# A change to a kernel

A Trainium2 kernel in Tile for eight cores. Each change is traced through the code before it is run; then its result is given, and at the end why.

## The inputs

From the reference program:

~~~python
kernel_name = 'mk_xattn_ffn_d1_seqx_r4_d2e700'
~~~

The reference program's inputs, by name, type and shape, before any split over the cores:

~~~text
x: bfloat16 [4, 512, 256]
ctx_1024: bfloat16 [4, 64, 256]
L0_xattn_Wq: bfloat16 [256, 256]
L0_xattn_bq: bfloat16 [256]
L0_xattn_Wk: bfloat16 [256, 256]
L0_xattn_bk: bfloat16 [256]
L0_xattn_Wv: bfloat16 [256, 256]
L0_xattn_bv: bfloat16 [256]
L0_xattn_We: bfloat16 [256, 256]
L0_xattn_be: bfloat16 [256]
L0_ffn_router_w: bfloat16 [256, 8]
L0_ffn_router_b: bfloat16 [8]
L0_ffn_expert_up: bfloat16 [8, 1024, 256]
L0_ffn_expert_down: bfloat16 [8, 256, 1024]
~~~

## The kernel

This version passes the check below.

~~~python
import contextlib
from concourse import mybir
from concourse import bass
from concourse.libnrt import PhysicalAddress, get_dma_mask_from_physical, logical_to_physical_core_id
ACT = mybir.ActivationFunctionType
ALU = mybir.AluOpType
AX = mybir.AxisListType
ET = mybir.EngineType
BF = mybir.dt.bfloat16
F32 = mybir.dt.float32
I32 = mybir.dt.int32
U32 = mybir.dt.uint32
def input_shard_spec():
    return {
        "x": (("core_a", "core_b"), "hbm", None),
        "ctx_1024": (("core_a", "core_b"), None, None),
        "L0_ffn_expert_up": (None, ("core_a", "core_b", "hbm"), None),
        "L0_ffn_expert_down": ("hbm", None, ("core_a", "core_b")),
    }
def kernel(tc, ins, outs):
    nc = tc.nc
    x = ins["x"]
    ctx = ins["ctx_1024"]
    pre = "L0_xattn_"
    out = outs[0]
    NE = 8
    with contextlib.ExitStack() as es:
        cp = es.enter_context(tc.sbuf_pool(name="consts", bufs=1))
        wp = es.enter_context(tc.sbuf_pool(name="weights", bufs=1))
        sp = es.enter_context(tc.sbuf_pool(name="work", bufs=1))
        hp = es.enter_context(tc.sbuf_pool(name="hid", bufs=5))
        pS = es.enter_context(tc.psum_pool(name="pS", bufs=2))
        pO = es.enter_context(tc.psum_pool(name="pO", bufs=1))
        pB = es.enter_context(tc.psum_pool(name="pB", bufs=2))
        es.enter_context(tc.manual_schedule(engines={ET.PE, ET.Activation, ET.DVE, ET.Pool, ET.SP}))
        def ps_s(shape, dt, name):
            return pS.tile(shape, dt, name=name, tag="s")
        def ps_o(i, shape, dt, name):
            return pO.tile(shape, dt, name=name, tag=f"o{i}")
        def ps_b(shape, dt, name):
            return pB.tile(shape, dt, name=name, tag="b")
        xt = sp.tile([128, 2, 256], BF, name="xt")
        ctx_sb = sp.tile([64, 256], BF, name="ctx_sb")
        wq = wp.tile([128, 2, 256], BF, name="wq")
        wk = wp.tile([128, 2, 256], BF, name="wk")
        wv = wp.tile([128, 2, 256], BF, name="wv")
        we = wp.tile([128, 2, 256], BF, name="we")
        rw = wp.tile([128, 2, 8], BF, name="rw")
        bia = cp.tile([128, 4, 256], BF, name="bia")
        rbb = cp.tile([128, 8], BF, name="rbb")
        def wview(n):
            return ins[n][:, :].rearrange("(k p) d -> p k d", p=128)
        nc.vector.memset(bia[:, 0:2], 0.0)
        nc.vector.memset(bia[:, 2:4], 0.0)
        def rview(n):
            return ins[n][:].rearrange("(o d) -> o d", o=1)
        def bview(n, w):
            return ins[n][:].rearrange("(o d) -> o d", o=1).to_broadcast([128, w])
        up_nat = wp.tile([128, NE, 256], BF, name="up_nat")
        dn_nat = wp.tile([128, 2, 4, 256], BF, name="dn_nat")
        nc.sync.dma_start(out=xt[:], in_=x[0].rearrange("(t p) d -> p t d", p=128))
        nc.scalar.dma_start(out=ctx_sb[:], in_=ctx[0])
        nc.scalar.preload_act_table_set("natural_log_exp_and_others")
        nc.sync.dma_start(out=wq[:], in_=wview(pre + "Wq"))
        nc.scalar.dma_start(out=wk[:], in_=wview(pre + "Wk"))
        nc.sync.dma_start(out=bia[0:1, 0, :], in_=rview(pre + "bq"))
        nc.scalar.dma_start(out=bia[0:1, 1, :], in_=rview(pre + "bk"))
        nc.sync.dma_start(out=up_nat[:], in_=ins["L0_ffn_expert_up"][:, :, :].rearrange("e f d -> f e d"))
        nc.sync.dma_start(out=wv[:], in_=wview(pre + "Wv"))
        nc.sync.dma_start(out=bia[0:1, 2, :], in_=rview(pre + "bv"))
        for k in range(2):
            nc.sync.dma_start(out=dn_nat[:, k], in_=ins["L0_ffn_expert_down"][:, k * 128:(k + 1) * 128, :].rearrange("e p f -> p e f"))
        nc.sync.dma_start(out=rw[:], in_=ins["L0_ffn_router_w"][:, :].rearrange("(k p) e -> p k e", p=128))
        nc.sync.dma_start(out=rbb[:], in_=bview("L0_ffn_router_b", 8))
        nc.sync.dma_start(out=we[:], in_=wview(pre + "We"))
        nc.sync.dma_start(out=bia[0:1, 3, :], in_=rview(pre + "be"))
        ident = cp.tile([128, 128], BF, name="ident")
        tri = cp.tile([128, 128], BF, name="tri")
        ones = cp.tile([128, 128], BF, name="ones")
        zer = cp.tile([128, 512], BF, name="zer")
        mask = cp.tile([128, 8, 64], BF, name="mask")
        sel = cp.tile([128, 4, 2, 64], BF, name="sel")
        iota256 = cp.tile([128, 256], BF, name="iota256")
        iota512 = cp.tile([128, 512], mybir.dt.int16, name="iota512")
        outTs = sp.tile([128, 2, 768], BF, name="outTs")
        o7 = sp.tile([128, 2, 256], BF, name="o7")
        iota8 = cp.tile([128, 4, 2], F32, name="iota8")
        eps = cp.tile([128, 1], F32, name="eps")
        zero8 = cp.tile([128, 8], F32, name="zero8")
        vbd = sp.tile([128, 8, 2, 17], BF, name="vbd")
        negm = sp.tile([128, 2, 2, 128], BF, name="negm")
        nc.vector.memset(eps[:], 1e-5)
        nc.vector.memset(vbd[:], 0.0)
        nc.vector.memset(vbd[0:64, :, 0, 16:17], 1.0)
        nc.vector.memset(vbd[64:128, :, 1, 16:17], 1.0)
        nc.vector.memset(negm[:], 0.0)
        nc.vector.memset(zero8[:], 0.0)
        nc.gpsimd.memset(ones[:], 1.0)
        nc.gpsimd.affine_select(out=ident[:], in_=ones[:], compare_op=ALU.is_equal, fill=0.0, base=0, pattern=[[-1, 128]], channel_multiplier=1)
        nc.gpsimd.memset(mask[:], 0.25)
        nc.gpsimd.affine_select(out=mask[:], in_=mask[:], compare_op=ALU.is_ge, fill=0.0, base=0, pattern=[[-16, 8], [0, 64]], channel_multiplier=1)
        nc.gpsimd.affine_select(out=mask[:], in_=mask[:], compare_op=ALU.is_ge, fill=0.0, base=15, pattern=[[16, 8], [0, 64]], channel_multiplier=-1)
        every = sp.tile([128, 2, 8, 256], BF, name="every")
        up_own = [wp.tile([128, 2, 2, 128], BF, name=f"up_own{g}") for g in range(4)]
        dn_own = [wp.tile([128, 2, 256], BF, name=f"dn_own{g}") for g in range(4)]
        up_all = [wp.tile([128, 8, 512], BF, name=f"up_all{g}") for g in range(4)]
        dn_all = [wp.tile([128, 8, 512], BF, name=f"dn_all{g}") for g in range(4)]
        cc = es.enter_context(tc.collective(
            replica_groups=[list(range(8))], sems=10,
            shared_outs=[t_[:] for t_ in up_all] + [t_[:] for t_ in dn_all] + [every[:]]))
        sem_i = [0]
        def bcast(dst, src):
            cs = cc.sems[sem_i[0]]
            sem_i[0] += 1
            inc = cc.remote_dma_broadcast_einops(dst, src, remote_sem=cs, repeat="R p f -> S p R f")
            cc.wait_inc(cs, inc, acquire=[dst])
        w_ps = {}
        def up_tp(g, pool=ps_s):
            tp = pool([128, 2, 2, 128], BF, f"tp_up{g}")
            for k in range(2):
                for e in range(2):
                    nc.tensor.transpose(tp[:, k, e, :], up_nat[:, g + 4 * e, k * 128:(k + 1) * 128], ident[:])
            w_ps["u", g] = tp
        def up_send(g, ev=nc.scalar.copy):
            ev(up_own[g][:], w_ps["u", g][:])
            bcast(up_all[g][:], up_own[g][:].rearrange("p k e f -> p (k e f)"))
        def dn_tp(g, pool=ps_s):
            tp = pool([128, 2, 256], BF, f"tp_dn{g}")
            for fh in range(2):
                for k in range(2):
                    nc.tensor.transpose(tp[:, fh, k * 128:(k + 1) * 128], dn_nat[:, k, g, fh * 128:(fh + 1) * 128], ident[:])
            w_ps["d", g] = tp
        def dn_send(g, ev=nc.scalar.copy):
            ev(dn_own[g][:], w_ps["d", g][:])
            bcast(dn_all[g][:], dn_own[g][:].rearrange("p h d -> p (h d)"))
        def up_w(e, k, f):
            return up_all[e // 2][:, f, (k * 2 + e % 2) * 128:(k * 2 + e % 2 + 1) * 128]
        def dn_w(e, f, d):
            o_ = (f % 2) * 256 + d * 128
            return dn_all[e // 2][:, (f // 2) * 2 + e % 2, o_:o_ + 128]
        warm_ps = ps_o(1, [128, 512], F32, "warm")
        def warm(n):
            for r in range(n):
                nc.tensor.matmul(warm_ps[:, 0:128], ones[:], ones[:], start=True, stop=True)
        warm(22)
        xn = sp.tile([128, 2, 256], BF, name="xn")
        xnT = sp.tile([128, 2, 2, 128], BF, name="xnT")
        qT = sp.tile([128, 2, 2, 128], BF, name="qT")
        st1 = sp.tile([128, 2, 6], F32, name="st1")
        mv1 = sp.tile([128, 2, 2], F32, name="mv1")
        rs1 = sp.tile([128, 2], F32, name="rs1")
        for t in range(2):
            nc.vector.bn_stats(out=st1[:, t, :], in_=xt[:, t, :])
            nc.vector.bn_aggr(out=mv1[:, t, :], in_=st1[:, t, :])
            nc.scalar.activation(rs1[:, t:t + 1], mv1[:, t, 1:2], ACT.Ln, bias=eps[:])
            nc.scalar.activation(rs1[:, t:t + 1], rs1[:, t:t + 1], ACT.Exp, scale=-0.5)
        for t in range(2):
            nc.vector.tensor_scalar(out=xn[:, t, :], in0=xt[:, t, :], scalar1=mv1[:, t, 0:1], scalar2=rs1[:, t:t + 1], op0=ALU.subtract, op1=ALU.mult)
        nc.gpsimd.memset(sel[:], 1.0)
        nc.gpsimd.affine_select(out=sel[:], in_=sel[:], compare_op=ALU.is_equal, fill=0.0, base=0, pattern=[[-2, 4], [-1, 2], [0, 64]], channel_multiplier=1)
        nc.gpsimd.affine_select(out=tri[:], in_=ones[:], compare_op=ALU.is_ge, fill=0.0, base=0, pattern=[[1, 128]], channel_multiplier=-1)
        nc.gpsimd.iota(iota8[:], pattern=[[1, 4], [4, 2]], base=0, channel_multiplier=0, allow_small_or_imprecise_dtypes=True)
        nc.gpsimd.iota(iota256[:], pattern=[[1, 256]], base=1, channel_multiplier=0, allow_small_or_imprecise_dtypes=True)
        ctxT = sp.tile([128, 2, 2, 64], BF, name="ctxT")
        tpc = ps_s([128, 2, 64], BF, "tp_ctx")
        for k in range(2):
            nc.tensor.transpose(tpc[:, k, :], ctx_sb[:, k * 128:(k + 1) * 128], ident[0:64, 0:64])
        nc.scalar.copy(ctxT[:], tpc[:].unsqueeze(2).to_broadcast([128, 2, 2, 64]))
        warm(9)
        for t in range(2):
            tp = ps_b([128, 2, 128], BF, "tp_x")
            for k in range(2):
                nc.tensor.transpose(tp[:, k, :], xn[:, t, k * 128:(k + 1) * 128], ident[:])
            nc.scalar.copy(xnT[:, t], tp[:])
            if t == 0:
                kps = ps_s([128, 2, 64], F32, "kps")
                for m in range(2):
                    for k in range(2):
                        nc.tensor.matmul(kps[:, m, :], wk[:, k, m * 128:(m + 1) * 128], ctxT[:, k, 0, :], start=(m == 0 and k == 0), stop=False, skip_group_check=True)
        qps = [ps_o(t, [128, 2, 128], F32, f"qps{t}") for t in range(2)]
        def q_main(t):
            for m in range(2):
                for k in range(2):
                    nc.tensor.matmul(qps[t][:, m, :], wq[:, k, m * 128:(m + 1) * 128], xnT[:, t, k, :], start=(m == 0 and k == 0), stop=False, skip_group_check=True)
        q_main(0)
        for m in range(2):
            nc.tensor.matmul(kps[:, m, :], bia[:, 1, m * 128:(m + 1) * 128], ones[:, 0:64], start=False, stop=True, skip_group_check=True)
        ksb = sp.tile([128, 2, 64], BF, name="ksb")
        nc.vector.tensor_copy(out=ksb[:], in_=kps[:])
        kbd = [sp.tile([128, 8, 64], BF, name=f"kbd{m}") for m in range(2)]
        for m in range(2):
            nc.vector.tensor_tensor(out=kbd[m][:], in0=ksb[:, m, :].unsqueeze(1).to_broadcast([128, 8, 64]), in1=mask[:], op=ALU.mult)
        for t in range(2):
            if t == 1:
                q_main(1)
            for m in range(2):
                nc.tensor.matmul(qps[t][:, m, :], bia[:, 0, m * 128:(m + 1) * 128], ones[:, 0:128], start=False, stop=True, skip_group_check=True)
            nc.scalar.copy(qT[:, :, t, :], qps[t][:])
        nmT = sp.tile([128, 2, 256], BF, name="nmT")
        STs = []
        def scores(g, t):
            S = ps_s([128, 8, 64], F32, f"S{g}{t}") if g == 0 else ps_o(t, [128, 8, 64], F32, f"S{g}{t}")
            nc.tensor.matmul(S[:].rearrange("p h s -> p (h s)"), qT[:, g, t, :], kbd[g][:].rearrange("p h s -> p (h s)"), start=True, stop=True)
            nc.vector.tensor_reduce(out=negm[:, t, g, 0:8], in_=S[:], axis=AX.X, op=ALU.max, negate=True)
        def st_first(g):
            ST = ps_b([128, 4, 256], F32, f"ST{g}")
            for jj in range(4):
                nc.tensor.matmul(ST[:, jj, :], kbd[g][:, 2 * jj:2 * jj + 2, :].rearrange("p h s -> p (h s)"),
                                 qT[:, g].rearrange("p t n -> p (t n)"), start=(jj % 2 == 0), stop=False, skip_group_check=True)
            STs.append(ST)
        def nm_transpose(g):
            tp = ps_s([128, 2, 128], BF, f"tp_m{g}")
            for t in range(2):
                nc.tensor.transpose(tp[:, t, :], negm[:, t, g, :], ident[:])
            if g == 0:
                nc.scalar.copy(nmT[:, g, :], tp[:].rearrange("p t n -> p (t n)"))
            else:
                nc.vector.tensor_copy(out=nmT[:, g, :], in_=tp[:].rearrange("p t n -> p (t n)"))
        eT = sp.tile([128, 8, 256], BF, name="eT")
        def st_second(g):
            for jj in range(4):
                nc.tensor.matmul(STs[g][:, jj, :], sel[:, jj].rearrange("p c s -> p (c s)"), nmT[:, g, :],
                                 start=False, stop=True, skip_group_check=True)
        def st_exp(g):
            for hf in range(2):
                nc.scalar.activation(eT[:, g * 4 + hf * 2:g * 4 + hf * 2 + 2, :], STs[g][:, hf * 2:hf * 2 + 2, :], ACT.Exp)
        scores(0, 0)
        up_tp(0, ps_b)
        up_send(0)
        scores(0, 1)
        scores(1, 0)
        scores(1, 1)
        vps = ps_b([128, 256], F32, "vps")
        for k in range(2):
            nc.tensor.matmul(vps[:], ctxT[:, k].rearrange("p c s -> p (c s)"), wv[:, k, :], start=(k == 0), stop=False)
        nc.tensor.matmul(vps[:], ones[:], bia[:, 2, :], start=False, stop=True)
        for c in range(2):
            nc.scalar.copy(vbd[c * 64:(c + 1) * 64, :, c, 0:16],
                           vps[c * 64:(c + 1) * 64, :].rearrange("p (j c d) -> p j c d", c=2, d=16)[:, :, c, :])
        st_first(0)
        nm_transpose(0)
        dn_tp(0)
        st_second(0)
        dn_send(0)
        st_exp(0)
        st_first(1)
        nc.gpsimd.iota(iota512[:], pattern=[[1, 512]], base=0, channel_multiplier=0, allow_small_or_imprecise_dtypes=True)
        nc.gpsimd.memset(zer[:], 0.0)
        nc.gpsimd.memset(outTs[:, :, 0:512], 0.0)
        nc.gpsimd.memset(o7[:], 0.0)
        nm_transpose(1)
        csum = ps_s([128, 8], F32, "csum")
        for k in range(2):
            nc.tensor.matmul(csum[:], ones[:], rw[:, k, :], start=(k == 0), stop=(k == 1))
        rwc = sp.tile([128, 2, 8], F32, name="rwc")
        rwh = sp.tile([128, 2, 8], BF, name="rwh")
        rwl = sp.tile([128, 2, 8], BF, name="rwl")
        nc.vector.scalar_tensor_tensor(out=rwc[:], in0=csum[:].unsqueeze(1).to_broadcast([128, 2, 8]), scalar=-1.0 / 256.0, in1=rw[:], op0=ALU.mult, op1=ALU.add)
        nc.vector.tensor_copy(out=rwh[:], in_=rwc[:])
        nc.vector.tensor_tensor(out=rwl[:], in0=rwc[:], in1=rwh[:], op=ALU.subtract)
        st_second(1)
        st_exp(1)
        x2l = sp.tile([128, 256], BF, name="x2l")
        x2 = sp.tile([128, 2, 256], F32, name="x2")
        x2b = sp.tile([128, 2, 256], BF, name="x2b")
        xn2 = sp.tile([128, 2, 256], BF, name="xn2")
        x2T = sp.tile([128, 2, 2, 128], BF, name="x2T")
        oTs = sp.tile([128, 2, 2, 128], BF, name="oTs")
        def attn_av(g):
            ops = ps_o(g, [128, 2, 4, 2, 17], F32, f"ops{g}")
            for t in range(2):
                for jj in range(4):
                    j = g * 4 + jj
                    nc.tensor.matmul(ops[:, t, jj].rearrange("p c d -> p (c d)"), eT[:, j, t * 128:(t + 1) * 128],
                                     vbd[:, j].rearrange("p c d -> p (c d)"), start=(t == 0 and jj == 0), stop=True, skip_group_check=True)
            rc = sp.tile([128, 16], F32, name=f"rc{g}")
            o = sp.tile([128, 16, 16], BF, name=f"o{g}")
            opv = ops.rearrange("p t j c d -> p (t j c) d")
            nc.vector.reciprocal(rc[:], opv[:, :, 16])
            nc.vector.tensor_tensor(out=o[:], in0=opv[:, :, 0:16], in1=rc[:].unsqueeze(2).to_broadcast([128, 16, 16]), op=ALU.mult)
            return o
        def attn_ot(g, tp, o):
            for t in range(2):
                nc.tensor.transpose(tp[:, t, :], o[:, t * 8:(t + 1) * 8, :].rearrange("p h d -> p (h d)"), ident[:])
            nc.vector.tensor_copy(out=oTs[:, g], in_=tp[:])
        def attn_we(g):
            for t in range(2):
                nc.tensor.matmul(aps[t][:], oTs[:, g, t, :], we[:, g, :], start=False, stop=(g == 1), skip_group_check=True)
        o_0 = attn_av(0)
        up_tp(1)
        aps = [None, None]
        for t in range(2):
            aps[t] = ps_b([128, 256], F32, f"aps{t}")
        attn_ot(0, ps_s([128, 2, 128], BF, "tp_o0"), o_0)
        up_send(1, nc.vector.tensor_copy)
        for t in range(2):
            nc.tensor.matmul(aps[t][:], ident[:], xt[:, t, :], start=True, stop=False, skip_group_check=True)
            nc.tensor.matmul(aps[t][:], ones[:], bia[:, 3, :], start=False, stop=False, skip_group_check=True)
        attn_we(0)
        o_1 = attn_av(1)
        dn_tp(1)
        dn_send(1)
        up_tp(2)
        up_send(2)
        attn_ot(1, ps_o(0, [128, 2, 128], BF, "tp_o1"), o_1)
        attn_we(1)
        oT_ps = [None, None]
        def zero_oT(i):
            oT_ps[i] = ps_o(i, [128, 2, 256], F32, f"oT_ps{i}")
            nc.tensor.matmul(oT_ps[i][:].rearrange("p d n -> p (d n)"), zer[:, 0:128], zer[:], start=True, stop=True)
        def rezero(i, n):
            for r in range(n):
                nc.tensor.matmul(oT_ps[i][:, r % 2, :], zer[:, 0:128], zer[:, 0:256], start=True, stop=True)
        st2 = sp.tile([128, 2, 6], F32, name="st2")
        mv2 = sp.tile([128, 2, 2], F32, name="mv2")
        rs2 = sp.tile([128, 2], F32, name="rs2")
        zero_oT(1)
        rezero(1, 2)
        nc.vector.bn_stats(out=st2[:, 0, :], in_=aps[0][:])
        nc.scalar.copy(x2b[:, 1, :], aps[1][:])
        nc.scalar.copy(x2b[:, 0, :], aps[0][:])
        nc.vector.bn_aggr(out=mv2[:, 0, :], in_=st2[:, 0, :])
        nc.vector.bn_stats(out=st2[:, 1, :], in_=aps[1][:])
        nc.vector.bn_aggr(out=mv2[:, 1, :], in_=st2[:, 1, :])
        for t in range(2):
            nc.scalar.activation(rs2[:, t:t + 1], mv2[:, t, 1:2], ACT.Ln, bias=eps[:])
            nc.scalar.activation(rs2[:, t:t + 1], rs2[:, t:t + 1], ACT.Exp, scale=-0.5)
        for t in (1, 0):
            tp = ps_s([128, 2, 128], BF, "tp_x2")
            for k in range(2):
                nc.tensor.transpose(tp[:, k, :], x2b[:, t, k * 128:(k + 1) * 128], ident[:])
            nc.vector.tensor_copy(out=x2T[:, t], in_=tp[:])
        for t in range(2):
            nc.scalar.copy(x2[:, t, :], aps[t][:])
        nc.gpsimd.tensor_tensor(out=x2l[:], in0=x2[:, 1, :], in1=x2b[:, 1, :], op=ALU.subtract)
        def make_xn2(t):
            nc.vector.tensor_scalar(out=xn2[:, t, :], in0=x2b[:, t, :], scalar1=mv2[:, t, 0:1], scalar2=rs2[:, t:t + 1], op0=ALU.subtract, op1=ALU.mult)
        make_xn2(0)
        rezero(1, 4)
        lps = ps_s([128, 2, 8], F32, "lps")
        for t in range(2):
            for k in range(2):
                for w_ in (rwh, rwl):
                    nc.tensor.matmul(lps[:, t, :], x2T[:, t, k, :], w_[:, k, :], start=(t == 0 and k == 0 and w_ is rwh), stop=(k == 1 and w_ is rwl), skip_group_check=True)
        lg = sp.tile([128, 2, 8], F32, name="lg")
        for t in range(2):
            nc.vector.scalar_tensor_tensor(out=lg[:, t, :], in0=lps[:, t, :], scalar=rs2[:, t:t + 1], in1=rbb[:], op0=ALU.mult, op1=ALU.add)
        mx = sp.tile([128, 2, 8], F32, name="mx")
        mi = sp.tile([128, 2, 8], U32, name="mi")
        for t in range(2):
            nc.vector.max(out=mx[:, t, :], in_=lg[:, t, :])
        for t in range(2):
            nc.vector.max_index(out=mi[:, t, :], in_max=mx[:, t, :], in_values=lg[:, t, :])
        nmx = sp.tile([128, 2], F32, name="nmx")
        nc.vector.tensor_scalar(out=nmx[:], in0=mx[:, :, 0], scalar1=-1.0, scalar2=None, op0=ALU.mult)
        rezero(1, 8)
        oh = sp.tile([128, 2, 2, 8], F32, name="oh")
        nc.vector.tensor_tensor(out=oh[:].rearrange("p t k e -> p t k e"),
                                in0=iota8[:].rearrange("p l h -> p (l h)").unsqueeze(1).unsqueeze(1).to_broadcast([128, 2, 2, 8]),
                                in1=mi[:, :, 0:2].unsqueeze(3).to_broadcast([128, 2, 2, 8]), op=ALU.is_equal)
        M = sp.tile([128, 2, 8], BF, name="M")
        nc.vector.tensor_tensor(out=M[:], in0=oh[:, :, 0, :], in1=oh[:, :, 1, :], op=ALU.add)
        make_xn2(1)
        ex = sp.tile([128, 2, 8], F32, name="ex")
        for t in range(2):
            nc.scalar.activation(ex[:, t, :], mx[:, t, :], ACT.Exp, bias=nmx[:, t:t + 1])
        nc.scalar.preload_act_table(ACT.Gelu)
        rps = ps_s([128, 3, 8], F32, "rps")
        nc.tensor.matmul(rps[:, 2, :], ones[:], M[:, 0, :], start=True, stop=False, skip_group_check=True)
        nc.tensor.matmul(rps[:, 2, :], ones[:], M[:, 1, :], start=False, stop=True, skip_group_check=True)
        nc.tensor.matmul(rps[:, 0, :], tri[:], M[:, 0, :], start=False, stop=True, skip_group_check=True)
        nc.tensor.matmul(rps[:, 1, :], tri[:], M[:, 1, :], start=False, stop=False, skip_group_check=True)
        nc.tensor.matmul(rps[:, 1, :], ones[:], M[:, 0, :], start=False, stop=True, skip_group_check=True)
        ci = sp.tile([128, 16], I32, name="ci")
        cnt, ofi = ci[:, 0:8], ci[:, 8:16]
        nc.vector.tensor_scalar(out=cnt, in0=rps[:, 2, :], scalar1=1.0, scalar2=None, op0=ALU.max)
        rk = sp.tile([128, 2, 8], F32, name="rk")
        nc.vector.tensor_tensor(out=rk[:], in0=rps[:, 0:2, :], in1=M[:], op=ALU.mult)
        P = sp.tile([128, 2, NE, 256], BF, name="P")
        tp_w = ps_o(0, [128, 2, 512], BF, "tp_w")
        dn_tp(2, lambda *a: tp_w[:, 0].rearrange("p (a b) -> p a b", a=2))
        up_tp(3, lambda *a: tp_w[:, 1].rearrange("p (a b c) -> p a b c", a=2, b=2))
        rezero(1, 2)
        def build_P(e, ts=(0, 1)):
            for t in ts:
                nc.vector.tensor_scalar(out=P[:, t, e, :], in0=iota256[:], scalar1=rk[:, t, e:e + 1], scalar2=None, op0=ALU.is_equal)
        build_P(0)
        why = "counts are at least 1 and at most 256 by construction"
        _, cnt_pe = nc.values_load_multi_w_load_instructions(ci[0:1, 0:8], engines=[ET.PE], min_val=1, max_val=256, skip_runtime_bounds_check_because=why)
        _, cnt_ac = nc.values_load_multi_w_load_instructions(ci[0:1, 0:8], engines=[ET.Activation], min_val=1, max_val=256, skip_runtime_bounds_check_because=why)
        incl = sp.tile([128, 8], F32, name="incl")
        offs = sp.tile([128, 8], F32, name="offs")
        cf = sp.tile([128, 8], F32, name="cf")
        dn_send(2, nc.vector.tensor_copy)
        nc.vector.tensor_copy(out=cf[:], in_=rps[:, 2, :])
        build_P(1)
        nc.vector.tensor_tensor_scan(out=incl[:], data0=cf[:], data1=zero8[:], initial=0.0, op0=ALU.add, op1=ALU.add)
        build_P(2)
        nc.vector.tensor_tensor(out=offs[:], in0=incl[:], in1=cf[:], op=ALU.subtract)
        nc.vector.memset(offs[:, NE - 1:NE], 512.0)
        sm = sp.tile([128, 2], F32, name="sm")
        wt = sp.tile([128, 2, 2], F32, name="wt")
        nc.vector.tensor_reduce(out=sm[:], in_=ex[:], axis=AX.X, op=ALU.add)
        nc.vector.tensor_copy(out=ofi, in_=offs[:])
        build_P(3, (0,))
        nc.vector.reciprocal(sm[:], sm[:])
        posm = sp.tile([128, 2, 8], F32, name="posm")
        nc.vector.scalar_tensor_tensor(out=posm[:], in0=rk[:], scalar=-1.0, in1=offs[:].unsqueeze(1).to_broadcast([128, 2, 8]), op0=ALU.add, op1=ALU.add)
        nc.vector.tensor_tensor(out=wt[:], in0=ex[:, :, 0:2], in1=sm[:].unsqueeze(2).to_broadcast([128, 2, 2]), op=ALU.mult)
        build_P(3, (1,))
        pos = sp.tile([128, 2, 2], F32, name="pos")
        pj = sp.tile([128, 2, 2, 8], F32, name="pj")
        nc.vector.tensor_tensor(out=pj[:], in0=oh[:], in1=posm[:].unsqueeze(2).to_broadcast([128, 2, 2, 8]), op=ALU.mult)
        build_P(4, (0,))
        nc.vector.tensor_reduce(out=pos[:], in_=pj[:], axis=AX.X, op=ALU.add)
        w7k = sp.tile([128, 2, 2], F32, name="w7k")
        w7 = sp.tile([128, 2], F32, name="w7")
        nc.vector.tensor_tensor(out=w7k[:], in0=wt[:], in1=oh[:, :, :, NE - 1], op=ALU.mult)
        build_P(4, (1,))
        nc.vector.tensor_reduce(out=w7[:], in_=w7k[:], axis=AX.X, op=ALU.add)
        why = why_off = "offsets are partial sums of counts that total 512"
        _, off_dv = nc.values_load_multi_w_load_instructions(ci[0:1, 8:16], engines=[ET.DVE], min_val=0, max_val=512, skip_runtime_bounds_check_because=why)
        off_ac = []
        dv7 = nc.vector.shape_register(0)
        def load_cnt_dv():
            _, cnt_dv = nc.values_load_multi_w_load_instructions(ci[0:1, 7:8], engines=[ET.DVE], min_val=1, max_val=256, skip_runtime_bounds_check_because="counts are at least 1 and at most 256 by construction")
            nc.vector.move_shape([dv7], [[(1, cnt_dv[0]), (256, 2)]])
        def load_off_ac():
            off_ac.extend(nc.values_load_multi_w_load_instructions(ci[0:1, 8:16], engines=[ET.Activation], min_val=0, max_val=512, skip_runtime_bounds_check_because=why_off)[1])
        Pw2 = sp.tile([128, 2, 2, 512], BF, name="Pw2")
        Pw = sp.tile([128, 2, 512], BF, name="Pw")
        Pw7 = sp.tile([128, 2, 256], BF, name="Pw7")
        PwT = sp.tile([128, 6, 256], BF, name="PwT")
        pe_sr, ac2, ac4 = {}, {}, {}
        xg, hid = {}, {}
        def gather(e):
            pe_sr[e] = nc.tensor.shape_register(e)
            nc.tensor.move_shape([pe_sr[e]], [[(1, cnt_pe[e])]])
            ac2[e] = nc.scalar.shape_register(2 * e)
            ac4[e] = nc.scalar.shape_register(2 * e + 1)
            nc.scalar.move_shape([ac2[e], ac4[e]], [[(1, cnt_ac[e]), (256, 2)], [(1, cnt_ac[e]), (256, 4)]])
            gps = ps_s([128, 2, 256], F32, "gps")
            for d in range(2):
                for t in range(2):
                    nc.tensor.matmul(gps[:, d, :].shape_from_register(pe_sr[e]), xn2[:, t, d * 128:(d + 1) * 128],
                                     P[:, t, e, :].shape_from_register(pe_sr[e]), start=(t == 0), stop=(t == 1))
            xg[e] = sp.tile([128, 2, 256], BF, name=f"xg{e}")
            nc.scalar.activation(xg[e][:].shape_from_register(ac2[e]), gps[:].shape_from_register(ac2[e]), ACT.Copy)
            hid[e] = hp.tile([128, 8, 256], BF, name="h")
        def up(e, hf):
            ups = ps_b([128, 4, 256], F32, "ups")
            for f4 in range(4):
                f = hf * 4 + f4
                for k in range(2):
                    nc.tensor.matmul(ups[:, f4, :].shape_from_register(pe_sr[e]), up_w(e, k, f),
                                     xg[e][:, k, :].shape_from_register(pe_sr[e]), start=(k == 0), stop=(k == 1))
            nc.scalar.activation(hid[e][:, hf * 4:hf * 4 + 4, :].shape_from_register(ac4[e]), ups[:].shape_from_register(ac4[e]), ACT.Gelu)
        def down(e, hf):
            o_ = oT_ps[e % 2]
            for d in range(2):
                for f in range(hf * 4, hf * 4 + 4):
                    nc.tensor.matmul(o_[:, d, :].shape_from_register(pe_sr[e]), dn_w(e, f, d),
                                     hid[e][:, f, :].shape_from_register(pe_sr[e]), start=(f == 0 and d == 0), stop=(f == 7), skip_group_check=True)
            if hf == 1:
                if e == NE - 1:
                    nc.vector.tensor_copy(out=o7[:].shape_from_register(dv7), in_=o_[:].shape_from_register(dv7))
                elif e % 2 == 0:
                    nc.vector.tensor_copy(out=outTs[:, :, bass.ds(off_dv[e], 256)], in_=o_[:])
                else:
                    nc.scalar.copy(outTs[:, :, bass.ds(off_ac[e], 256)], o_[:])
        def pw_build(t):
            for k in range(2):
                nc.vector.tensor_scalar(out=Pw2[:, t, k, :], in0=iota512[:], scalar1=pos[:, t, k:k + 1], scalar2=wt[:, t, k:k + 1], op0=ALU.is_equal, op1=ALU.mult)
            nc.vector.tensor_tensor(out=Pw[:, t, :], in0=Pw2[:, t, 0, :], in1=Pw2[:, t, 1, :], op=ALU.add)
        def pw7_build():
            for t in range(2):
                nc.vector.tensor_scalar(out=Pw7[:, t, :], in0=iota256[:], scalar1=rk[:, t, 7:8], scalar2=w7[:, t:t + 1], op0=ALU.is_equal, op1=ALU.mult)
        def pw_transpose(s2):
            tp = ps_s([128, 2, 256], BF, "tp_p")
            for s in range(2):
                for t in range(2):
                    nc.tensor.transpose(tp[:, s, t * 128:(t + 1) * 128], Pw[:, t, (s2 * 2 + s) * 128:(s2 * 2 + s + 1) * 128], ident[:])
            nc.vector.tensor_copy(out=PwT[:, s2 * 2:s2 * 2 + 2, :], in_=tp[:])
        def pw7_transpose():
            tp = ps_s([128, 2, 256], BF, "tp_p7")
            for s in range(2):
                for t in range(2):
                    nc.tensor.transpose(tp[:, s, t * 128:(t + 1) * 128], Pw7[:, t, s * 128:(s + 1) * 128], ident[:])
            nc.vector.tensor_copy(out=PwT[:, 4:6, :], in_=tp[:])
        gather(0)
        up_send(3)
        up(0, 0)
        gather(1)
        up(0, 1)
        zero_oT(0)
        load_off_ac()
        gather(2)
        for e in range(NE - 2):
            up(e + 1, 0)
            down(e, 0)
            up(e + 1, 1)
            down(e, 1)
            if e + 5 < NE:
                build_P(e + 5)
            if e + 3 < NE:
                gather(e + 3)
            if e == 0:
                dn_tp(3)
                dn_send(3, nc.vector.tensor_copy)
            if e in (1, 2):
                pw_build(e - 1)
            if e == 3:
                pw7_build()
            if e in (4, 5):
                pw_transpose(e - 4)
        load_cnt_dv()
        up(7, 0)
        pw7_transpose()
        down(6, 0)
        down(6, 1)
        up(7, 1)
        down(7, 0)
        oS = sp.tile([128, 6, 256], BF, name="oS")
        yps = [ps_b([128, 256], F32, f"yps{t}") for t in (1, 0)][::-1]
        nc.tensor.matmul(yps[1][:], ident[:], x2b[:, 1, :], start=True, stop=False)
        nc.tensor.matmul(yps[1][:], ident[:], x2l[:], start=False, stop=False)
        yo = sp.tile([128, 2, 256], BF, name="yo")
        def combine(s, t):
            nc.tensor.matmul(yps[t][:], PwT[:, s, t * 128:(t + 1) * 128], oS[:, s, :], start=(s == 0 and t == 0), stop=(s == 5))
        for s2 in range(2):
            tp = ps_s([128, 2, 256], BF, "tp_s")
            for s in range(2):
                for d in range(2):
                    nc.tensor.transpose(tp[:, s, d * 128:(d + 1) * 128], outTs[:, d, (s2 * 2 + s) * 128:(s2 * 2 + s + 1) * 128], ident[:])
            if s2 == 0:
                nc.vector.tensor_copy(out=oS[:, 0:2, :], in_=tp[:])
            else:
                nc.scalar.copy(oS[:, 2:4, :], tp[:])
        down(7, 1)
        for s in range(4):
            combine(s, 0)
        tp7 = [ps_o(s, [128, 256], BF, f"tp_7{s}") for s in range(2)]
        for s in range(2):
            for d in range(2):
                nc.tensor.transpose(tp7[s][:, d * 128:(d + 1) * 128], o7[:, d, s * 128:(s + 1) * 128], ident[:])
        nc.vector.tensor_copy(out=oS[:, 4, :], in_=tp7[0][:])
        nc.scalar.copy(oS[:, 5, :], tp7[1][:])
        for s in range(4):
            combine(s, 1)
        for t in range(2):
            combine(4, t)
            combine(5, t)
        nc.vector.tensor_tensor(out=yo[:, 0, :], in0=yps[0][:], in1=x2[:, 0, :], op=ALU.add)
        nc.scalar.copy(yo[:, 1, :], yps[1][:])
        of = out[:, :, :].rearrange("b l d -> (b l) d").rearrange("(r t p) d -> t p r d", r=8, p=128)
        for arm in tc.SwitchCoreId([ET.Pool, ET.SP], n=256):
            rank = arm.logical % 8
            phys = [logical_to_physical_core_id(arm.logical - rank + r, arm.node_id_4, trn_type="TRN2") for r in range(8)]
            masks = [get_dma_mask_from_physical(p_, phys[0]) for p_ in phys]
            dst = PhysicalAddress.from_phys(phys[0])
            for t in range(2):
                cc.remote_dma(every[:, t, rank], yo[:, t, :], remote_sem=cc.sems[8 + t],
                              pid=dst.pnc, routing_id=dst.rid, dma_engine_mask=masks[rank])
                if rank == 0:
                    cc.wait_inc(cc.sems[8 + t], sum(m.bit_count() for m in masks), acquire=[every[:, t]])
            if rank == 0:
                for t in range(2):
                    nc.sync.dma_start(out=of[t], in_=every[:, t])
~~~

## The check

Each version is built for the chip and then run in the instruction-level simulator with its race detector on. The run must end, and the outputs must be finite and agree with the reference within bounds. A version can fail by a data race, a semaphore race, a deadlock, NaN or inf, wrong values, a read of memory that it has not written, or a refusal by the build. The simulator fills memory that was never written with NaN and refuses most reads of bytes that still belong to an earlier tile. Tile gives a tile its slot at its first write; tiles of one tag take their slots in the order in which the code first writes them, while other ready work may be reordered; a deadlock over slots is found when the kernel is built.

## Change 1, to the kernel above

~~~diff
--- before.py
+++ after.py
@@ -63,8 +63,6 @@
         nc.scalar.preload_act_table_set("natural_log_exp_and_others")
         nc.sync.dma_start(out=wq[:], in_=wview(pre + "Wq"))
         nc.scalar.dma_start(out=wk[:], in_=wview(pre + "Wk"))
-        nc.sync.dma_start(out=bia[0:1, 0, :], in_=rview(pre + "bq"))
-        nc.scalar.dma_start(out=bia[0:1, 1, :], in_=rview(pre + "bk"))
         nc.sync.dma_start(out=up_nat[:], in_=ins["L0_ffn_expert_up"][:, :, :].rearrange("e f d -> f e d"))
         nc.sync.dma_start(out=wv[:], in_=wview(pre + "Wv"))
         nc.sync.dma_start(out=bia[0:1, 2, :], in_=rview(pre + "bv"))
@@ -97,6 +95,8 @@
         nc.vector.memset(zero8[:], 0.0)
         nc.gpsimd.memset(ones[:], 1.0)
         nc.gpsimd.affine_select(out=ident[:], in_=ones[:], compare_op=ALU.is_equal, fill=0.0, base=0, pattern=[[-1, 128]], channel_multiplier=1)
+        nc.gpsimd.dma_start(out=bia[0:1, 1, :], in_=rview(pre + "bk"))
+        nc.gpsimd.dma_start(out=bia[0:1, 0, :], in_=rview(pre + "bq"))
         nc.gpsimd.memset(mask[:], 0.25)
         nc.gpsimd.affine_select(out=mask[:], in_=mask[:], compare_op=ALU.is_ge, fill=0.0, base=0, pattern=[[-16, 8], [0, 64]], channel_multiplier=1)
         nc.gpsimd.affine_select(out=mask[:], in_=mask[:], compare_op=ALU.is_ge, fill=0.0, base=15, pattern=[[16, 8], [0, 64]], channel_multiplier=-1)
@@ -224,8 +224,8 @@
         def st_exp(g):
             for hf in range(2):
                 nc.scalar.activation(eT[:, g * 4 + hf * 2:g * 4 + hf * 2 + 2, :], STs[g][:, hf * 2:hf * 2 + 2, :], ACT.Exp)
+        up_tp(0, ps_b)
         scores(0, 0)
-        up_tp(0, ps_b)
         up_send(0)
         scores(0, 1)
         scores(1, 0)
@@ -261,11 +261,11 @@
         st_second(1)
         st_exp(1)
         x2l = sp.tile([128, 256], BF, name="x2l")
+        x2b = sp.tile([128, 256], BF, name="x2b")
         x2 = sp.tile([128, 2, 256], F32, name="x2")
-        x2b = sp.tile([128, 2, 256], BF, name="x2b")
         xn2 = sp.tile([128, 2, 256], BF, name="xn2")
-        x2T = sp.tile([128, 2, 2, 128], BF, name="x2T")
-        oTs = sp.tile([128, 2, 2, 128], BF, name="oTs")
+        x2T = sp.tile([128, 2, 256], BF, name="x2T")
+        oTs = sp.tile([128, 2, 256], BF, name="oTs")
         def attn_av(g):
             ops = ps_o(g, [128, 2, 4, 2, 17], F32, f"ops{g}")
             for t in range(2):
@@ -282,22 +282,28 @@
         def attn_ot(g, tp, o):
             for t in range(2):
                 nc.tensor.transpose(tp[:, t, :], o[:, t * 8:(t + 1) * 8, :].rearrange("p h d -> p (h d)"), ident[:])
-            nc.vector.tensor_copy(out=oTs[:, g], in_=tp[:])
+            nc.vector.tensor_copy(out=oTs[:, g, :], in_=tp[:].rearrange("p t n -> p (t n)"))
         def attn_we(g):
             for t in range(2):
-                nc.tensor.matmul(aps[t][:], oTs[:, g, t, :], we[:, g, :], start=False, stop=(g == 1), skip_group_check=True)
+                nc.tensor.matmul(aps[:, t, 0:256], oTs[:, g, t * 128:(t + 1) * 128], we[:, g, :], start=False, stop=(g == 1), skip_group_check=True)
+            for d in range(2):
+                nc.tensor.matmul(xTp[:, d, 0:256], we[:, g, d * 128:(d + 1) * 128], oTs[:, g, :], start=False, stop=(g == 1), skip_group_check=True)
         o_0 = attn_av(0)
         up_tp(1)
-        aps = [None, None]
-        for t in range(2):
-            aps[t] = ps_b([128, 256], F32, f"aps{t}")
         attn_ot(0, ps_s([128, 2, 128], BF, "tp_o0"), o_0)
-        up_send(1, nc.vector.tensor_copy)
-        for t in range(2):
-            nc.tensor.matmul(aps[t][:], ident[:], xt[:, t, :], start=True, stop=False, skip_group_check=True)
-            nc.tensor.matmul(aps[t][:], ones[:], bia[:, 3, :], start=False, stop=False, skip_group_check=True)
+        up_send(1)
+        o_1 = attn_av(1)
+        aps = ps_b([128, 2, 512], F32, "aps")
+        xTp = ps_b([128, 2, 512], F32, "xTp")
+        for t in range(2):
+            nc.tensor.matmul(aps[:, t, 0:256], ident[:], xt[:, t, :], start=True, stop=False, skip_group_check=True)
+            nc.tensor.matmul(aps[:, t, 0:256], ones[:], bia[:, 3, :], start=False, stop=False, skip_group_check=True)
+        for d in range(2):
+            for t in range(2):
+                nc.tensor.matmul(xTp[:, d, t * 128:(t + 1) * 128], xt[:, t, d * 128:(d + 1) * 128], ident[:], start=(t == 0), stop=False, skip_group_check=True)
+            for t in range(2):
+                nc.tensor.matmul(xTp[:, d, t * 128:(t + 1) * 128], bia[:, 3, d * 128:(d + 1) * 128], ones[:], start=False, stop=False, skip_group_check=True)
         attn_we(0)
-        o_1 = attn_av(1)
         dn_tp(1)
         dn_send(1)
         up_tp(2)
@@ -314,37 +320,35 @@
         st2 = sp.tile([128, 2, 6], F32, name="st2")
         mv2 = sp.tile([128, 2, 2], F32, name="mv2")
         rs2 = sp.tile([128, 2], F32, name="rs2")
+        dn_tp(2)
         zero_oT(1)
-        rezero(1, 2)
-        nc.vector.bn_stats(out=st2[:, 0, :], in_=aps[0][:])
-        nc.scalar.copy(x2b[:, 1, :], aps[1][:])
-        nc.scalar.copy(x2b[:, 0, :], aps[0][:])
-        nc.vector.bn_aggr(out=mv2[:, 0, :], in_=st2[:, 0, :])
-        nc.vector.bn_stats(out=st2[:, 1, :], in_=aps[1][:])
-        nc.vector.bn_aggr(out=mv2[:, 1, :], in_=st2[:, 1, :])
-        for t in range(2):
-            nc.scalar.activation(rs2[:, t:t + 1], mv2[:, t, 1:2], ACT.Ln, bias=eps[:])
-            nc.scalar.activation(rs2[:, t:t + 1], rs2[:, t:t + 1], ACT.Exp, scale=-0.5)
-        for t in (1, 0):
-            tp = ps_s([128, 2, 128], BF, "tp_x2")
-            for k in range(2):
-                nc.tensor.transpose(tp[:, k, :], x2b[:, t, k * 128:(k + 1) * 128], ident[:])
-            nc.vector.tensor_copy(out=x2T[:, t], in_=tp[:])
-        for t in range(2):
-            nc.scalar.copy(x2[:, t, :], aps[t][:])
-        nc.gpsimd.tensor_tensor(out=x2l[:], in0=x2[:, 1, :], in1=x2b[:, 1, :], op=ALU.subtract)
-        def make_xn2(t):
-            nc.vector.tensor_scalar(out=xn2[:, t, :], in0=x2b[:, t, :], scalar1=mv2[:, t, 0:1], scalar2=rs2[:, t:t + 1], op0=ALU.subtract, op1=ALU.mult)
-        make_xn2(0)
         rezero(1, 4)
+        for t in range(2):
+            nc.vector.bn_stats(out=st2[:, t, :], in_=aps[:, t, 0:256])
+        for t in range(2):
+            nc.vector.bn_aggr(out=mv2[:, t, :], in_=st2[:, t, :])
+        for d in range(2):
+            nc.scalar.copy(x2T[:, d, :], xTp[:, d, 0:256])
+        dn_send(2)
+        nc.scalar.activation(rs2[:], mv2[:, :, 1], ACT.Ln, bias=eps[:])
+        nc.scalar.activation(rs2[:], rs2[:], ACT.Exp, scale=-0.5)
         lps = ps_s([128, 2, 8], F32, "lps")
         for t in range(2):
             for k in range(2):
                 for w_ in (rwh, rwl):
-                    nc.tensor.matmul(lps[:, t, :], x2T[:, t, k, :], w_[:, k, :], start=(t == 0 and k == 0 and w_ is rwh), stop=(k == 1 and w_ is rwl), skip_group_check=True)
+                    nc.tensor.matmul(lps[:, t, :], x2T[:, k, t * 128:(t + 1) * 128], w_[:, k, :], start=(t == 0 and k == 0 and w_ is rwh), stop=(k == 1 and w_ is rwl), skip_group_check=True)
+        l1 = sp.tile([128, 2, 8], F32, name="l1")
         lg = sp.tile([128, 2, 8], F32, name="lg")
-        for t in range(2):
-            nc.vector.scalar_tensor_tensor(out=lg[:, t, :], in0=lps[:, t, :], scalar=rs2[:, t:t + 1], in1=rbb[:], op0=ALU.mult, op1=ALU.add)
+        nmr = sp.tile([128, 2], F32, name="nmr")
+        nc.vector.tensor_tensor(out=l1[:], in0=lps[:], in1=rs2[:].unsqueeze(2).to_broadcast([128, 2, 8]), op=ALU.mult)
+        nc.vector.scalar_tensor_tensor(out=nmr[:], in0=mv2[:, :, 0], scalar=-1.0, in1=rs2[:], op0=ALU.mult, op1=ALU.mult)
+        nc.vector.tensor_tensor(out=lg[:], in0=l1[:], in1=rbb[:].unsqueeze(1).to_broadcast([128, 2, 8]), op=ALU.add)
+        for t in range(2):
+            nc.scalar.activation(xn2[:, t, :], aps[:, t, 0:256], ACT.Identity, scale=rs2[:, t:t + 1], bias=nmr[:, t:t + 1])
+        nc.scalar.copy(x2[:], aps[:, :, 0:256])
+        nc.scalar.preload_act_table(ACT.Gelu)
+        nc.gpsimd.tensor_copy(out=x2b[:], in_=x2[:, 1, :])
+        nc.gpsimd.tensor_tensor(out=x2l[:], in0=x2[:, 1, :], in1=x2b[:], op=ALU.subtract)
         mx = sp.tile([128, 2, 8], F32, name="mx")
         mi = sp.tile([128, 2, 8], U32, name="mi")
         for t in range(2):
@@ -352,7 +356,7 @@
         for t in range(2):
             nc.vector.max_index(out=mi[:, t, :], in_max=mx[:, t, :], in_values=lg[:, t, :])
         nmx = sp.tile([128, 2], F32, name="nmx")
-        nc.vector.tensor_scalar(out=nmx[:], in0=mx[:, :, 0], scalar1=-1.0, scalar2=None, op0=ALU.mult)
+        nc.vector.tensor_scalar(out=nmx[:], in0=mx[:, :, 0], scalar1=-0.5, scalar2=None, op0=ALU.mult)
         rezero(1, 8)
         oh = sp.tile([128, 2, 2, 8], F32, name="oh")
         nc.vector.tensor_tensor(out=oh[:].rearrange("p t k e -> p t k e"),
@@ -360,11 +364,11 @@
                                 in1=mi[:, :, 0:2].unsqueeze(3).to_broadcast([128, 2, 2, 8]), op=ALU.is_equal)
         M = sp.tile([128, 2, 8], BF, name="M")
         nc.vector.tensor_tensor(out=M[:], in0=oh[:, :, 0, :], in1=oh[:, :, 1, :], op=ALU.add)
-        make_xn2(1)
         ex = sp.tile([128, 2, 8], F32, name="ex")
-        for t in range(2):
-            nc.scalar.activation(ex[:, t, :], mx[:, t, :], ACT.Exp, bias=nmx[:, t:t + 1])
-        nc.scalar.preload_act_table(ACT.Gelu)
+        th = sp.tile([128, 2, 8], F32, name="th")
+        def softmax_exp():
+            for t in range(2):
+                nc.scalar.activation(th[:, t, :], mx[:, t, :], ACT.Tanh, scale=0.5, bias=nmx[:, t:t + 1])
         rps = ps_s([128, 3, 8], F32, "rps")
         nc.tensor.matmul(rps[:, 2, :], ones[:], M[:, 0, :], start=True, stop=False, skip_group_check=True)
         nc.tensor.matmul(rps[:, 2, :], ones[:], M[:, 1, :], start=False, stop=True, skip_group_check=True)
@@ -377,9 +381,7 @@
         rk = sp.tile([128, 2, 8], F32, name="rk")
         nc.vector.tensor_tensor(out=rk[:], in0=rps[:, 0:2, :], in1=M[:], op=ALU.mult)
         P = sp.tile([128, 2, NE, 256], BF, name="P")
-        tp_w = ps_o(0, [128, 2, 512], BF, "tp_w")
-        dn_tp(2, lambda *a: tp_w[:, 0].rearrange("p (a b) -> p a b", a=2))
-        up_tp(3, lambda *a: tp_w[:, 1].rearrange("p (a b c) -> p a b c", a=2, b=2))
+        up_tp(3, lambda *a: ps_o(0, *a))
         rezero(1, 2)
         def build_P(e, ts=(0, 1)):
             for t in ts:
@@ -391,32 +393,35 @@
         incl = sp.tile([128, 8], F32, name="incl")
         offs = sp.tile([128, 8], F32, name="offs")
         cf = sp.tile([128, 8], F32, name="cf")
-        dn_send(2, nc.vector.tensor_copy)
         nc.vector.tensor_copy(out=cf[:], in_=rps[:, 2, :])
         build_P(1)
         nc.vector.tensor_tensor_scan(out=incl[:], data0=cf[:], data1=zero8[:], initial=0.0, op0=ALU.add, op1=ALU.add)
         build_P(2)
         nc.vector.tensor_tensor(out=offs[:], in0=incl[:], in1=cf[:], op=ALU.subtract)
         nc.vector.memset(offs[:, NE - 1:NE], 512.0)
-        sm = sp.tile([128, 2], F32, name="sm")
-        wt = sp.tile([128, 2, 2], F32, name="wt")
-        nc.vector.tensor_reduce(out=sm[:], in_=ex[:], axis=AX.X, op=ALU.add)
         nc.vector.tensor_copy(out=ofi, in_=offs[:])
         build_P(3, (0,))
-        nc.vector.reciprocal(sm[:], sm[:])
         posm = sp.tile([128, 2, 8], F32, name="posm")
         nc.vector.scalar_tensor_tensor(out=posm[:], in0=rk[:], scalar=-1.0, in1=offs[:].unsqueeze(1).to_broadcast([128, 2, 8]), op0=ALU.add, op1=ALU.add)
-        nc.vector.tensor_tensor(out=wt[:], in0=ex[:, :, 0:2], in1=sm[:].unsqueeze(2).to_broadcast([128, 2, 2]), op=ALU.mult)
         build_P(3, (1,))
         pos = sp.tile([128, 2, 2], F32, name="pos")
         pj = sp.tile([128, 2, 2, 8], F32, name="pj")
         nc.vector.tensor_tensor(out=pj[:], in0=oh[:], in1=posm[:].unsqueeze(2).to_broadcast([128, 2, 2, 8]), op=ALU.mult)
         build_P(4, (0,))
         nc.vector.tensor_reduce(out=pos[:], in_=pj[:], axis=AX.X, op=ALU.add)
+        build_P(4, (1,))
+        sm = sp.tile([128, 2], F32, name="sm")
+        wt = sp.tile([128, 2, 2], F32, name="wt")
         w7k = sp.tile([128, 2, 2], F32, name="w7k")
         w7 = sp.tile([128, 2], F32, name="w7")
+        exd = sp.tile([128, 2, 8], F32, name="exd")
+        nc.vector.tensor_scalar(out=exd[:], in0=th[:], scalar1=-1.0, scalar2=1.0, op0=ALU.mult, op1=ALU.add)
+        nc.vector.reciprocal(exd[:], exd[:])
+        nc.vector.scalar_tensor_tensor(out=ex[:], in0=th[:], scalar=1.0, in1=exd[:], op0=ALU.add, op1=ALU.mult)
+        nc.vector.tensor_reduce(out=sm[:], in_=ex[:], axis=AX.X, op=ALU.add)
+        nc.vector.reciprocal(sm[:], sm[:])
+        nc.vector.tensor_tensor(out=wt[:], in0=ex[:, :, 0:2], in1=sm[:].unsqueeze(2).to_broadcast([128, 2, 2]), op=ALU.mult)
         nc.vector.tensor_tensor(out=w7k[:], in0=wt[:], in1=oh[:, :, :, NE - 1], op=ALU.mult)
-        build_P(4, (1,))
         nc.vector.tensor_reduce(out=w7[:], in_=w7k[:], axis=AX.X, op=ALU.add)
         why = why_off = "offsets are partial sums of counts that total 512"
         _, off_dv = nc.values_load_multi_w_load_instructions(ci[0:1, 8:16], engines=[ET.DVE], min_val=0, max_val=512, skip_runtime_bounds_check_because=why)
@@ -492,6 +497,7 @@
         up(0, 0)
         gather(1)
         up(0, 1)
+        softmax_exp()
         zero_oT(0)
         load_off_ac()
         gather(2)
@@ -522,7 +528,7 @@
         down(7, 0)
         oS = sp.tile([128, 6, 256], BF, name="oS")
         yps = [ps_b([128, 256], F32, f"yps{t}") for t in (1, 0)][::-1]
-        nc.tensor.matmul(yps[1][:], ident[:], x2b[:, 1, :], start=True, stop=False)
+        nc.tensor.matmul(yps[1][:], ident[:], x2b[:], start=True, stop=False)
         nc.tensor.matmul(yps[1][:], ident[:], x2l[:], start=False, stop=False)
         yo = sp.tile([128, 2, 256], BF, name="yo")
         def combine(s, t):
~~~

### Trace

1. The hunks in order.
 - Bias loads: `bq` and `bk` move from the SP and ACT queues to the Pool queue, writing `bia[0:1, 0]` and `bia[0:1, 1]`.
 - `up_tp(0, ps_b)` goes ahead of `scores(0, 0)`: tags `b` and `s`.
 - `x2b` becomes [128, 256]; `x2T` and `oTs` become [128, 2, 256].
 - `attn_we` writes `aps[:, t, 0:256]` and a new `xTp[:, d, 0:256]`, both [128, 2, 512] F32 in tag `b`; `o_1` is made earlier; `up_send(1)` evacuates on ACT.
 - `dn_tp(2)`/`dn_send(2)` move forward, in tag `s`; statistics, logits and `xn2` are rewritten with `l1`, `nmr`, Identity.
 - Gelu table preload moves earlier; `ex` by Exp is replaced with `th` by Tanh inside `softmax_exp()`.
 - `up_tp(3)` takes `ps_o(0, ...)`; `tp_w` goes.
 - `sm`, `wt`, `w7k`, `w7` move down, with new `exd` and `ex` work reading `th`.
 - `softmax_exp()` is called after `up(0, 1)`; `yps[1]` reads `x2b[:]`.

2. Bias loads. `nc.vector.memset(bia[:, 0:2], 0.0)` is traced before both loads, so the write-after-write order is kept by Tile. The first readers are the matmuls with `bia[:, 1, ...]` and `bia[:, 0, ...]`, traced later. Source and destination are both bfloat16 by the old SP/ACT loads, and a plain load from the Pool queue is legal. Closed.

3. Does `up_tp(0, ps_b)` before `scores(0, 0)` close a slot cycle? Tag `b` has two slots; before it came two `tp_x` tiles, both evacuated by `nc.scalar.copy(xnT[:, t], tp[:])`. The tile holds [128, 2, 2, 128] BF, 1 KiB. `up_send(0)` evacuates it on ACT and needs only PE work already issued. `scores(0, 0)` uses tag `s`, whose holders `tp_ctx` and `kps` are read earlier. No cycle.

4. PSUM space: `b` is sized by `ST` at 4 KiB, two banks, times two is four banks; `s` two; `o0`, `o1` two. The sum is eight. `aps` and `xTp` are 2 × 512 × 4 = 4096 bytes, exactly the existing slot size. Nothing grows.

5. Accumulation in `xTp`. Index `d` picks one 2 KiB bank. For d = 0: t = 0 has start=True on columns 0:128, clearing the bank's bits; t = 1 has start=False on columns 128:256, where the bits are clear, so it overwrites, as the PSUM page of the Trainium skill states for a matmul without the first flag. The bias matmuls and `attn_we` then add. d = 1 repeats in the next bank. The products: `xt[:, t, d-slice]` transposed by `ident` gives x transposed; `bia[:, 3, d-slice]` against `ones` gives be per row; `we[:, g, d-slice]` against `oTs[:, g, :]` gives [128, 256]. All are right. `aps[:, t]` likewise has one start per bank.

6. Slots of `b` for `aps`/`xTp`: earlier tiles are `ST0` and `ST1`, released by `st_exp`. The later `ups` needs `aps` freed; its last readers are `nc.scalar.activation(xn2...)` and `nc.scalar.copy(x2[:], aps[:, :, 0:256])`, issued on ACT ahead of every Gelu. `xTp` is freed by the `x2T` copies. Closed.

7. Tag `s` onward: `tp_o0`, `tp_dn1`, `tp_up2`, `tp_dn2`, `lps`, `rps`, `gps`. `tp_dn2` needs `tp_dn1`, read by `dn_send(1)`; `lps` needs `tp_up2`, read by `up_send(2)`; `rps` needs `tp_dn2`, read by `dn_send(2)` on ACT, already traced. Tag `o0`: `tp_o1` is read by `attn_ot`, then `tp_up3`, read by `up_send(3)` before `zero_oT(0)`. The lambda passes shape, dtype, name in `ps_o`'s order. Broadcast semaphores: u0, d0, u1, d1, u2, d2, u3, d3 take indices 0 to 7, with 8 and 9 left for the result. Count unchanged.

8. Logits. `l1` takes `lps` from PSUM and `rs2` from SBUF, one PSUM input, legal. `nmr` = −mean × rs2, and `xn2` = rs2·x + nmr is the layernorm. `x2T` is [128, d, 256] and is read as `x2T[:, k, t * 128:(t + 1) * 128]`, matching. `x2b` is written by Pool from SBUF `x2`, before `x2l` and the `yps` matmul. No Pool operand lies in PSUM.

9. The new softmax arithmetic: `nmx` = −0.5·max, `th` = tanh((l − max)/2), and (1 + th)/(1 − th) = exp(l − max). `th` is at most 0, so 1 − th lies in [1, 2] and the reciprocal is safe. The formula is right if `th` holds values when read.

10. Who writes `th`, and when? The only writer is inside a function body: `nc.scalar.activation(th[:, t, :], mx[:, t, :], ACT.Tanh, scale=0.5, bias=nmx[:, t:t + 1])` under `def softmax_exp():`. The definition issues nothing. The single call is `softmax_exp()` after `up(0, 1)`, which follows `gather(0)`, `up_send(3)`, `up(0, 0)`, `gather(1)`.

11. Who reads `th`? `nc.vector.tensor_scalar(out=exd[:], in0=th[:], ...)` and `nc.vector.scalar_tensor_tensor(out=ex[:], in0=th[:], ...)`. Are they within a function called later? Their indentation is that of the kernel's main body, right after `build_P(4, (1,))` and before `why = why_off`. They are traced at that point, ahead of `gather` even being defined. The read therefore comes before the sole write in trace order.

12. Could the dependency tracking still put Tanh first? Tile derives read-after-write from accesses already traced; at the `exd` read no write of `th` exists, so no such edge is made. The later Tanh becomes a write after a read and has to follow the DVE reads. DVE and ACT are moreover under `tc.manual_schedule`. A tile gets its slot at its first write, so at the read `th` has no written bytes at all. In the simulator those bytes are NaN or another tile's. The consumers `ex`, `sm`, `wt`, `w7`, then `Pw2` would all be poisoned, yet the read itself is met first. No memset of `th` is printed.

13. The remaining places. `ex` is now written by DVE before `sm` reads it; `wt` precedes `w7k` and `pw_build`. `pos` and `posm` do not depend on `th`. The final `yps[1]` matmul with `x2b[:]` has shape [128, 256]. All hold.

14. Weighing. One fault stands, certain on every schedule: `th` is read by DVE in the main body before the only call that writes it. It should be met as a read of memory never written, on the first read into `exd`. NaN further on is a later face of the same fault, and a refusal by the builder at the unplaced tile is the less likely alternative.

Verdict before the run: it reads memory that it has not written, or goes out of bounds (chance of passing: 3 in 100).

### Result

The version read memory that it had not written, or went out of bounds.

~~~text
concourse.bass_interp.WorkerFailure: Worker process crashed during simulation: 3 (exit code 1), 4 (exit code 1), 5 (exit code 1)
Worker 3 raised RuntimeError: Attempt to read data for sbuf tensor th_519 (id: 86) accessed memory that's uninitialized
(The other workers' errors are in this exception's `raised`, and on stderr.)
~~~

## Trying a fix

Steps 10 to 12 found it: `th_519` in the message is `th`, read into `exd` before the only `softmax_exp()` call. The repair moves the readers behind that call, rather than the call forward, so Tanh keeps its place after `up(0, 1)`; `pw_build` and `pw7_build` still come later.

~~~diff
--- before.py
+++ after.py
@@ -416,12 +416,4 @@
         w7 = sp.tile([128, 2], F32, name="w7")
         exd = sp.tile([128, 2, 8], F32, name="exd")
-        nc.vector.tensor_scalar(out=exd[:], in0=th[:], scalar1=-1.0, scalar2=1.0, op0=ALU.mult, op1=ALU.add)
-        nc.vector.reciprocal(exd[:], exd[:])
-        nc.vector.scalar_tensor_tensor(out=ex[:], in0=th[:], scalar=1.0, in1=exd[:], op0=ALU.add, op1=ALU.mult)
-        nc.vector.tensor_reduce(out=sm[:], in_=ex[:], axis=AX.X, op=ALU.add)
-        nc.vector.reciprocal(sm[:], sm[:])
-        nc.vector.tensor_tensor(out=wt[:], in0=ex[:, :, 0:2], in1=sm[:].unsqueeze(2).to_broadcast([128, 2, 2]), op=ALU.mult)
-        nc.vector.tensor_tensor(out=w7k[:], in0=wt[:], in1=oh[:, :, :, NE - 1], op=ALU.mult)
-        nc.vector.tensor_reduce(out=w7[:], in_=w7k[:], axis=AX.X, op=ALU.add)
         why = why_off = "offsets are partial sums of counts that total 512"
         _, off_dv = nc.values_load_multi_w_load_instructions(ci[0:1, 8:16], engines=[ET.DVE], min_val=0, max_val=512, skip_runtime_bounds_check_because=why)
@@ -499,4 +491,12 @@
         up(0, 1)
         softmax_exp()
+        nc.vector.tensor_scalar(out=exd[:], in0=th[:], scalar1=-1.0, scalar2=1.0, op0=ALU.mult, op1=ALU.add)
+        nc.vector.reciprocal(exd[:], exd[:])
+        nc.vector.scalar_tensor_tensor(out=ex[:], in0=th[:], scalar=1.0, in1=exd[:], op0=ALU.add, op1=ALU.mult)
+        nc.vector.tensor_reduce(out=sm[:], in_=ex[:], axis=AX.X, op=ALU.add)
+        nc.vector.reciprocal(sm[:], sm[:])
+        nc.vector.tensor_tensor(out=wt[:], in0=ex[:, :, 0:2], in1=sm[:].unsqueeze(2).to_broadcast([128, 2, 2]), op=ALU.mult)
+        nc.vector.tensor_tensor(out=w7k[:], in0=wt[:], in1=oh[:, :, :, NE - 1], op=ALU.mult)
+        nc.vector.tensor_reduce(out=w7[:], in_=w7k[:], axis=AX.X, op=ALU.add)
         zero_oT(0)
         load_off_ac()
~~~

Each read of `th` now follows both Tanh writes, so Tile orders DVE behind ACT. The moved chain feeds only `pw_build` and `pw7_build`, called in the later expert loop. No tile, slot or semaphore count changes, and nothing that Tanh waits for stands behind the moved DVE work. A second fault hidden in the rewritten `aps`/`xTp` section or in the Tanh table remains possible, but the trace of those parts found none. Chance of passing: 86 in 100.

The patched version passed the check.

The run confirms that moving the eight vector lines cures the fault: both reads of `th` now follow both Tanh writes, and the bounds on the outputs hold (the patched version was not run on a chip). The added order is only the data dependency. What it gives up is the weight arithmetic's early place on DVE, where later vector work now queues behind the wait for Tanh. Calling `softmax_exp()` in the main body ahead of the readers would also put the write first (not run).

## Why change 1 failed

The deciding rule comes from the check's own terms and Tile's tracking: a read can wait only for a write already traced, and the simulator refuses most reads of bytes without a write, these DVE reads of `th` among them. Before the change, the Exp loop that wrote `ex` stood in the main body ahead of the reduction into `sm`, so the order of the lines protected the reads.

A chip would be harmed too (not run): `ex`, `sm`, `wt`, `w7` would be computed from whatever bytes lay in `th`, so the expert weights would be wrong.

The trace in hindsight. The forecast before the first run was right, and steps 10 and 11 decided it. Recounted and found to hold: two banks per `b` tile and eight in all, 4096 bytes for `aps` and `xTp`, eight broadcasts on indices 0 to 7, and 1 − `th` between 1 and 2. The result settles the doubt in step 14: the builder accepted the program and the simulator refused the read. Step 12's claim that the missing write leaves no edge rests on Tile's tracking as described, and the message agrees with it. The closures of the other changes are borne out, on the simulator only, by the patched version, which keeps those lines and passed.

To carry over. When a change moves a tile's only write into a helper function, find the helper's call and check that every read of the tile is issued after that call, not merely after the definition.
